# A change to a kernel

A Trainium2 kernel in raw Bass for eight cores. Each change is traced through the code before it is run; then its result is given, and at the end why.

## The inputs

From the reference program:

~~~python
kernel_name = 'mk_sandwich_d1_jaxref_1024_7ab660'
~~~

The reference program's inputs, by name, type and shape, before any split over the cores:

~~~text
L0_attn_x: float32 [8, 2048, 1024]
L0_attn_Wq: float32 [1024, 1024]
L0_attn_bq: float32 [1024]
L0_attn_Wk: float32 [1024, 1024]
L0_attn_bk: float32 [1024]
L0_attn_Wv: float32 [1024, 1024]
L0_attn_bv: float32 [1024]
L0_attn_Wo: float32 [1024, 1024]
L0_attn_bo: float32 [1024]
L0_ffn_ln1_g: float32 [1024]
L0_ffn_ln1_b: float32 [1024]
L0_ffn_ln2_g: float32 [1024]
L0_ffn_ln2_b: float32 [1024]
L0_ffn_Wq: float32 [1024, 1024]
L0_ffn_bq: float32 [1024]
L0_ffn_Wk: float32 [1024, 1024]
L0_ffn_bk: float32 [1024]
L0_ffn_Wv: float32 [1024, 1024]
L0_ffn_bv: float32 [1024]
L0_ffn_Wp: float32 [1024, 1024]
L0_ffn_bp: float32 [1024]
L0_ffn_gate_W: float32 [1024, 8]
L0_ffn_gate_b: float32 [8]
L0_ffn_exp_W1: float32 [8, 1024, 4096]
L0_ffn_exp_b1: float32 [8, 4096]
L0_ffn_exp_W2: float32 [8, 4096, 1024]
L0_ffn_exp_b2: float32 [8, 1024]
~~~

## The kernel

This version passes the check below. Parts that the changes do not touch are left out, as marked.

~~~python
import numpy as np
import ml_dtypes
from contextlib import ExitStack
import concourse.bass as bass
import concourse.mybir as mybir
from concourse.alu_op_type import AluOpType as OP
import concourse.bass_utils as bass_utils
F32 = mybir.dt.float32
BF16 = mybir.dt.bfloat16
I32 = mybir.dt.int32
AF = mybir.ActivationFunctionType
AX = mybir.AxisListType
D = 1024
T = 2048
NT = 16
NKC = 8
NPAIR = 8
NE = 8
LN_EPS = 1e-5
NEG = -1.0e9
UNIT0 = [0, 32, 96, 192]
N_UNIT = 320
CONV = [0, 1, 2, 3, 4, 5, 8, 9, 10, 11, 12, 13]
PACE = [10 * n // 3 for n in range(168)]
RING = 7
GROUPS = [("T", 0, 0, 0, 4), ("K", 0, 0, 0, 8), ("V", 0, 0, 0, 8), ("Q", 0, 0, 0, 8), ("T", 0, 1, 0, 4)]
# ... lines 27 to 42 left out
DONE = {}
# ... lines 44 to 46 left out
    DONE[_k, _a, _s] = _n
    DONE[_k, _a, _s, _i] = _n
N_GROUP = _n
BESIDE = {(0, 0): [("K", 0, 1), ("V", 0, 1), ("Q", 0, 1), ("T", 0, 2)],
# ... lines 51 to 57 left out
TAIL = [("O", 1, 3), ("T", 2, 2), ("L", 2, 2), ("T", 2, 3), ("L", 2, 3)]
COUNT = {"K": 8, "V": 8, "Q": 8, "O": 8, "T": 4, "B": 2, "L": 1}
STEPS = {"K": 8, "V": 8, "Q": 8, "O": 8, "T": 2, "B": 8, "L": 4}
H_SLOT = [[0, 1, 3, 4], [4, 2, 0, 1], [1, 1, 1, 1]]
Q_SLOT = [[2, 0, 1, 3], [3, 4, 2, 0]]
def share(a, qs, k):
    total = sum(COUNT[g[0]] * STEPS[g[0]] for g in BESIDE[a, qs])
    units = 8 * (4 * qs + 4) - 4
    return min(total, total * (k + 1) // units)
def context_step(i):
    return max(i + 2, 5 + i // 2)
NV = 39
TRASH = T
FAR = 1.0e6
def build_nc():
    nc = bass.Bass("TRN2", target_bir_lowering=False)
    def din(name, shape, dt=F32):
        return nc.dram_tensor(name, shape, dt, kind="ExternalInput").ap()
# ... lines 76 to 91 left out
    out_h = nc.dram_tensor("out", [T, D], F32, kind="ExternalOutput").ap()
    x1s_h = nc.dram_tensor("x1s", [T, D], F32, kind="Internal").ap()
    u_h = nc.dram_tensor("u_rows", [T + 128, D], F32, kind="Internal").ap()
    h2_h = nc.dram_tensor("h2_rows", [T + 128, D], BF16, kind="Internal").ap()
    web_h = nc.dram_tensor("web", [(NE - 1) * 6 * 128, 8192], BF16, kind="Internal").ap()
    wb_h = [nc.dram_tensor("wb%d" % i, [128, NKC * D], BF16, kind="Internal").ap() for i in range(5)]
    x_r = x_h.rearrange("(t p) d -> t p d", p=128)
    out_r = out_h.rearrange("(t p) d -> t p d", p=128)
    x1s_r = x1s_h.rearrange("(t p) d -> t p d", p=128)
    with ExitStack() as ctx:
        def sbt(name, shape, dt):
            return ctx.enter_context(nc.sbuf_tensor(name, shape, dt))
        def psb(name, shape, dt):
            return ctx.enter_context(nc.psum_tensor(name, shape, dt))
        def sem(name):
            return ctx.enter_context(nc.semaphore(name))
        identb = sbt("IDB", [128, 128], BF16)[:]
        MASK = sbt("MASK", [128, 128], BF16)
        PPB = sbt("PPB", [128, 80], F32)
        GWSB = sbt("GWSB", [128, 64], BF16)
        GB = sbt("GB", [128, 8], F32)
        LG = sbt("LG", [128, 128], F32)
        ST = sbt("ST", [128, 48], F32)
        XM = sbt("XM", [128, 16], F32)
        XR2 = sbt("XR2", [128, 32], F32)
        att_ctx = ExitStack()
        def sba(name, shape, dt):
            return att_ctx.enter_context(nc.sbuf_tensor(name, shape, dt))
        KT = sba("KT", [128, 16384], BF16)
        VT = sba("VT", [128, 16384], BF16)
        WS = [None, None, None]
        for i in (0, 2, 1):
            WS[i] = sba("WS%d" % i, [128, 8192], BF16)
        SL = [sba("SL%d" % i, [128, 4096], BF16) for i in range(5)]
        PR = [sba("PR%d" % i, [128, 1024], BF16) for i in range(RING)]
        Z = [sba("Z%d" % i, [128, 4096], BF16) for i in range(2)]
        ONE = sba("ONE", [128, 64], BF16)
        RB = sba("RB", [128, 512], F32)
        BOB = sba("BOB", [128, 1024], F32)
        X = [sba("X%d" % i, [128, 1024], F32) for i in range(2)]
        Y = [sba("Y%d" % i, [128, 1024], F32) for i in range(2)]
        att_ctx.close()
        exp_ctx = ExitStack()
        def sbx(name, shape, dt):
            return exp_ctx.enter_context(nc.sbuf_tensor(name, shape, dt))
        UPP = sbx("UPP", [128, 128], BF16)
        ONES = sbx("ONES", [128, 128], BF16)
        RC = sbx("RC", [128, 480], F32)
        B1A = sbx("B1A", [128, 256], F32)
        OH = sbx("OH", [128, 256], F32)
        RW = sbx("RW", [128, 512], F32)
        MB = sbx("MB", [128, 128], BF16)
        SLI = sbx("SLI", [128, 96], I32)
        WIX = sbx("WIX", [128, NV * 6], I32)
        WJX = sbx("WJX", [128, NV * 4], I32)
        BIX = sbx("BIX", [128, NV], I32)
        VOH = sbx("VOH", [128, NV * 8], F32)
        SB = sbx("SB", [128, 192], BF16)
        IOB = sbx("IOB", [128, 192], BF16)
        WF = sbx("WF", [128, 64], F32)
        META = sbx("META", [128, 2 * NV], I32)
# ... lines 153 to 156 left out
        W1C = [W1P[c // 2][:, (c % 2) * 4096:(c % 2) * 4096 + 4096] for c in range(6)] + [w[:] for w in W1S]
        W2C = [W2P[c // 2][:, (c % 2) * 4096:(c % 2) * 4096 + 4096] for c in range(6)] + [w[:] for w in W2S]
        MID = sbx("MID", [128, 2 * 4096], BF16)
        XG = [sbx("XG%d" % i, [128, 1024], BF16) for i in range(4)]
        XT = [sbx("XT%d" % i, [128, 1024], BF16) for i in range(2)]
        YS = [sbx("YS%d" % i, [128, 1024], F32) for i in range(2)]
# ... lines 163 to 168 left out
        cS = psb("cS", [128, 512], F32)
        fb = [psb("fb%d" % i, [128, 512], F32) for i in range(2)]
        banks = [sc[0][:, 0:512], sc[0][:, 512:1024], sc[1][:, 0:512], sc[1][:, 512:1024], cV[:], cS[:], fb[0][:], fb[1][:]]
        XL = [X[tt % 2][:] if tt < 12 else SL[3 + (tt - 12) // 2][:].bitcast(F32)[:, (tt % 2) * 1024:(tt % 2) * 1024 + 1024]
              for tt in range(NT)]
        FX = [W1C[tt // 2].bitcast(F32)[:, (tt % 2) * 1024:(tt % 2) * 1024 + 1024] for tt in range(NT)]
        FU = [W2C[tt // 2].bitcast(F32)[:, (tt % 2) * 1024:(tt % 2) * 1024 + 1024] for tt in range(NT)]
        banksb = [b.bitcast(BF16) for b in banks]
# ... lines 177 to 187 left out
        EPS = ST[:, 24:25]
# ... lines 189 to 197 left out
        METAF = META[:].bitcast(F32)
        AH = [YS[0][:].bitcast(BF16), YS[1][:].bitcast(BF16)]
        HT = B2B[:].bitcast(BF16)[:, 0:32 * NV]
        BV = MID[:, 0:5 * 32 * NV]
        d_const = sem("d_const")
        d_gw = sem("d_gw")
        d_x = [sem("d_x%d" % i) for i in range(4)]
        d_ws = [sem("d_ws%d" % i) for i in range(3)]
        d_wl = [sem("d_wl%d" % i) for i in range(3)]
        d_cw = [sem("d_cw%d" % i) for i in range(5)]
        d_bob = sem("d_bob")
        d_x1s = [sem("d_x1s0"), sem("d_x1s1")]
        d_route = sem("d_route")
        d_zero = sem("d_zero")
        d_cv = [sem("d_cv0"), sem("d_cv1")]
        d_ust = [sem("d_ust0"), sem("d_ust1")]
        d_xl = [sem("d_xl%d" % i) for i in range(4)]
        d_h2 = sem("d_h2")
        d_xg = [sem("d_xg%d" % i) for i in range(4)]
        d_w1 = [sem("d_w1_%d" % i) for i in range(8)]
        d_w2 = [sem("d_w2_%d" % i) for i in range(8)]
# ... lines 219 to 226 left out
        v_z = sem("v_z")
# ... lines 228 to 230 left out
        v_x1 = sem("v_x1")
        v_u = sem("v_u")
# ... lines 233 to 243 left out
        t_f = sem("t_f")
# ... lines 245 to 249 left out
        t_h = sem("t_h")
# ... lines 251 to 256 left out
        s_gelu = sem("s_gelu")
# ... lines 258 to 260 left out
        W_K, W_V, W_Q, W_O = [0, 1], [1, 2], [2, 0], [0, 1]
        XR = [X[0], X[1], Y[0], Y[1]]
        def sp(q):
            q.dma_start(out=identb, in_=identb_h).then_inc(d_const, 16)
            for tt in range(4):
                q.dma_start(out=XR[tt][:], in_=x_r[tt]).then_inc(d_x[tt], 16)
            q.dma_start(out=PPB[:], in_=pp_h).then_inc(d_const, 16)
            q.dma_start(out=MASK[:], in_=mask_h).then_inc(d_const, 16)
            q.dma_start(out=GB[:], in_=gb_h.partition_broadcast(128)).then_inc(d_const, 16)
            for tt in range(4, NT):
                q.wait_ge(v_z, tt - 3)
                q.dma_start(out=XR[tt % 4][:], in_=x_r[tt]).then_inc(d_x[tt % 4], 16)
            q.wait_ge(v_set, 1)
            for k in range(2):
                q.dma_start(out=u_h[TRASH:TRASH + 128, k * 512:(k + 1) * 512], in_=RB[:]).then_inc(d_zero, 16)
            q.dma_start(out=h2_h[TRASH:TRASH + 128, :], in_=RB[:].bitcast(BF16)).then_inc(d_zero, 16)
            q.dma_start(out=BOB[:], in_=abo_h.partition_broadcast(128)).then_inc(d_bob, 16)
            for sl in range(2):
                q.wait_ge(v_z, 13 + sl)
                q.dma_start(out=X[sl][:], in_=x_r[sl]).then_inc(d_x[sl], 16)
            q.wait_ge(d_cw[0], 16)
            q.wait_ge(t_f, DONE["K", 0, 3])
            q.dma_start(out=WS[0][:], in_=wb_h[0]).then_inc(d_wl[0], 16)
            q.wait_ge(d_cw[1], 16)
            q.wait_ge(t_f, DONE["V", 0, 3])
            q.dma_start(out=WS[1][:], in_=wb_h[1]).then_inc(d_wl[1], 16)
            q.wait_ge(d_cw[2], 16)
            q.wait_ge(t_f, DONE["Q", 0, 3])
            q.dma_start(out=WS[2][:], in_=wb_h[2]).then_inc(d_wl[2], 16)
            for tt in range(NT):
                sl = tt % 2
                if tt == 14:
                    q.wait_ge(d_cw[3], 16)
                    q.wait_ge(t_f, DONE["O", 0, 3, 3])
                    q.dma_start(out=WS[0][:], in_=wb_h[3]).then_inc(d_wl[0], 16)
                q.wait_ge(v_x1, tt + 1)
                q.dma_start(out=x1s_r[tt], in_=X[sl][:]).then_inc(d_x1s[sl], 16)
                if 1 <= tt < NT - 1:
                    q.wait_ge(v_z, 16 + tt)
                    q.wait_ge(d_x1s[1 - sl], 16 * ((tt - 1) // 2 + 1))
                    q.dma_start(out=X[1 - sl][:], in_=x_r[tt + 1]).then_inc(d_x[1 - sl], 16)
            q.wait_ge(v_f, DONE["O", 0, 3])
            q.dma_start(out=BOB[:], in_=fbp_h.partition_broadcast(128)).then_inc(d_bob, 16)
            for sl in range(2):
                q.wait_ge(v_z, 31 + sl)
                q.wait_ge(d_x1s[sl], 16 * 8)
                q.dma_start(out=X[sl][:], in_=x1s_r[sl]).then_inc(d_x[sl], 16)
            q.wait_ge(d_cw[4], 16)
            q.wait_ge(t_f, DONE["K", 1, 3])
            q.dma_start(out=WS[1][:], in_=wb_h[4]).then_inc(d_wl[1], 16)
            for tt in range(NT):
                sl = tt % 2
                if tt == 13:
                    q.wait_ge(t_c, 2 * N_UNIT)
                    q.dma_start(out=UPP[:], in_=upper_h).then_inc(d_route, 16)
                    q.dma_start(out=RC[:], in_=rc_h).then_inc(d_route, 16)
                    q.dma_start(out=B1A[:], in_=eb1_h).then_inc(d_route, 16)
                if tt == 8:
                    for k in range(4):
                        q.wait_ge(t_f, DONE["O", 1, k // 2])
                        q.dma_start(out=XL[12 + k], in_=x1s_r[12 + k]).then_inc(d_xl[k], 16)
                q.wait_ge(v_u, tt + 1)
                q.dma_start(out=u_h[tt * 128:(tt + 1) * 128, :], in_=XL[tt]).then_inc(d_ust[sl], 16)
                if 1 <= tt < 11:
                    q.wait_ge(v_z, 32 + tt)
                    q.wait_ge(d_ust[1 - sl], 16 * ((tt - 1) // 2 + 1))
                    q.dma_start(out=X[1 - sl][:], in_=x1s_r[tt + 1]).then_inc(d_x[1 - sl], 16)
                q.wait_ge(v_z, 33 + tt)
                q.dma_start(out=h2_h[tt * 128:(tt + 1) * 128, :],
                            in_=Z[(tt // 4) % 2][:, (tt % 4) * 1024:(tt % 4 + 1) * 1024]).then_inc(d_h2, 16)
            q.wait_ge(t_h, NV * 32)
            for tt in range(NT):
                q.dma_start(out=FX[tt], in_=x1s_r[tt]).then_inc(d_fx, 16)
            q.wait_ge(t_y, NV * 8)
            q.wait_ge(d_add, 16 * NV)
            for tt in range(NT):
                q.dma_start(out=FU[tt], in_=u_h[tt * 128:(tt + 1) * 128, :]).then_inc(d_fu[tt], 16)
            for tt in range(NT):
                q.wait_ge(v_out, tt + 1)
                q.dma_start(out=out_r[tt], in_=FX[tt]).then_inc(d_out, 16)
            q.wait_ge(d_out, 16 * NT)
        def pool(g):
            for tt in range(4):
                g.wait_ge(d_x[tt], 16)
            g.dma_start(out=wslot(0), in_=wsrc(aW["k"])).then_inc(d_ws[0], 16)
            g.dma_start(out=wslot(1), in_=wsrc(aW["v"])).then_inc(d_ws[1], 16)
# ... lines 347 to 371 left out
            def load_first(w_h, chunk, signal, c):
                for h in range(2):
                    g.dma_start(out=chunk[:, h * 2048:(h + 1) * 2048],
                                in_=w_h[c * 256:(c + 1) * 256, :].rearrange("(p h) x -> h p x", h=2)[h]).then_inc(signal, 16)
            def load_pair(v, j, pair, signal):
                at = v * 6 + j
                g.indirect_dma_start(out=pair[:], out_offset=None, in_=web_h,
                                     in_offset=bass.IndirectOffsetOnAxis(ap=WIX[:, at:at + 1], axis=0),
                                     bounds_check=last_row, oob_is_err=False).then_inc(signal, 16)
            def load_f32(v, w_h, c, chunk, signal):
                for h in range(2):
                    at = v * 4 + 2 * (c - 6) + h
                    g.indirect_dma_start(out=chunk[:, h * 2048:(h + 1) * 2048], out_offset=None, in_=w_h,
                                         in_offset=bass.IndirectOffsetOnAxis(ap=WJX[:, at:at + 1], axis=0),
                                         bounds_check=last_f32, oob_is_err=False).then_inc(signal, 16)
            def load_w1(v, c):
                if c == 0 and v <= 7:
                    for k in range(2):
                        g.wait_ge(d_cv[k], 16 * 12 * v)
                if c < 6:
                    g.wait_ge(t_h, (v - 1) * 32 + 4 * c + 8)
                    load_pair(v, c // 2, W1P[c // 2], d_w1[c])
                else:
                    g.wait_ge(t_h, (v - 1) * 32 + 4 * c + 4)
                    load_f32(v, w1_h, c, W1C[c], d_w1[c])
            def load_w2(v, c):
                if c < 6:
                    g.wait_ge(t_y, (v - 1) * 8 + c + 2)
                    load_pair(v, 3 + c // 2, W2P[c // 2], d_w2[c])
                else:
                    g.wait_ge(t_y, (v - 1) * 8 + c + 1)
                    load_f32(v, w2_h, c, W2C[c], d_w2[c])
            def load_b2(v):
                if v >= 1:
                    g.wait_ge(v_y, 2 * v)
                g.indirect_dma_start(out=B2B[:], out_offset=None, in_=eb2_h,
                                     in_offset=bass.IndirectOffsetOnAxis(ap=BIX[:, v:v + 1], axis=0),
                                     bounds_check=last_expert, oob_is_err=False).then_inc(d_b2, 16)
            def gather_x(v):
                if v >= 4:
                    g.wait_ge(t_xt, v - 3)
                g.indirect_dma_start(out=XG[v % 4][:], out_offset=None, in_=h2_h,
                                     in_offset=bass.IndirectOffsetOnAxis(ap=META[:, 2 * v:2 * v + 1], axis=0),
                                     bounds_check=last_token, oob_is_err=False).then_inc(d_xg[v % 4], 16)
            def add_out(v):
                g.wait_ge(v_ys, v + 1)
                if v >= 1:
                    g.wait_ge(d_add, 16 * v)
                g.indirect_dma_start(out=u_h, out_offset=bass.IndirectOffsetOnAxis(ap=META[:, 2 * v:2 * v + 1], axis=0),
                                     in_=YS[v % 2][:], in_offset=None, compute_op=OP.add).then_inc(d_add, 16)
            g.wait_ge(t_c, 2 * N_UNIT)
            g.wait_ge(t_f, DONE["Q", 1, 3])
            for c in range(8):
                if c >= 1:
                    at = c - 1
                    g.wait_ge(d_w1[at if at >= 6 else at // 2 * 2], 64 if at < 6 and at % 2 == 1 else 32)
                load_first(w1_h, W1C[c], d_w1[c if c >= 6 else c // 2 * 2], c)
            g.wait_ge(v_meta, 1)
            g.wait_ge(v_ix, 1)
            g.wait_ge(t_f, N_GROUP)
            g.wait_ge(v_f, N_GROUP)
            for sl in range(2):
                g.wait_ge(d_ust[sl], 16 * 8)
            g.wait_ge(d_h2, 16 * NT)
            g.wait_ge(d_zero, 48)
            for v in range(3):
                gather_x(v)
# ... lines 439 to 455 left out
        def pe(t):
            count = [0]
            def bank():
                g = count[0]
                if g >= 2:
                    t.wait_ge(v_f, g - 1)
                return g % 2
            def closed(i):
                count[0] += 1
                i.then_inc(t_f, 1)
# ... lines 466 to 510 left out
            def bias_row(a):
                t.wait_ge(d_wl[a], 16 * (a + 1))
                t.wait_ge(v_bv, a + 1)
                for ds in range(2):
                    b = bank()
                    for kc in range(NKC):
                        i = t.matmul(out=fb[b][:], lhsT=bvw[:, kc * 128:(kc + 1) * 128],
                                     rhs=WS[W_O[a]][:, kc * 1024 + ds * 512:kc * 1024 + ds * 512 + 512],
                                     start=(kc == 0), stop=(kc == 7))
                        if kc == 7:
                            closed(i)
                        yield
            def logits(s):
                t.wait_ge(d_gw, 16)
                t.wait_ge(v_f, DONE["T", 2, s])
                b = bank()
                for i4 in range(4):
                    for kc in range(NKC):
                        i = t.matmul(out=fb[b][:, i4 * 8:(i4 + 1) * 8],
                                     lhsT=SL[H_SLOT[2][s]][:, kc * 512 + i4 * 128:kc * 512 + i4 * 128 + 128],
                                     rhs=GWSB[:, kc * 8:(kc + 1) * 8], start=(kc == 0), stop=(kc == 7))
                    if i4 == 3:
                        closed(i)
                    yield
            def work(kind, a, s, first=0, n=None):
                if kind == "T":
                    return turn(a, s)
                if kind == "B":
                    return bias_row(a)
                if kind == "L":
                    return logits(s)
                return project(kind, a, s, first, COUNT[kind] if n is None else n)
# ... lines 543 to 623 left out
            def transpose_x(v):
                t.wait_ge(d_xg[v % 4], 16 * (v // 4 + 1))
                if v >= 1:
                    t.wait_ge(s_gelu, (v - 1) * 32 + 29)
                for kc in range(NKC):
                    i = t.transpose(out=banksb[0][:, kc * 128:(kc + 1) * 128], in_=XG[v % 4][:, kc * 128:(kc + 1) * 128],
                                    identity=identb)
                i.then_inc(t_xt, 1)
            def landed(signals, c, v):
                if c >= 6:
                    t.wait_ge(signals[c], 32 * (v + 1))
                elif c % 2 == 0:
                    t.wait_ge(signals[c], 16 * (v + 4))
            transpose_x(0)
            for v in range(NV):
                for hc in range(32):
                    c = hc // 4
                    if hc % 4 == 0:
                        landed(d_w1, c, v)
                    if hc == 0:
                        t.wait_ge(v_xt, v + 1)
                    if hc >= 4:
                        t.wait_ge(s_gelu, v * 32 + hc - 3)
                    elif hc >= 1 and v >= 1:
                        t.wait_ge(s_gelu, (v - 1) * 32 + 29 + hc)
                    for kc in range(NKC):
                        i = t.matmul(out=banks[hc % 4][:, 0:128], lhsT=W1C[c][:, kc * 512 + (hc % 4) * 128:kc * 512 + (hc % 4) * 128 + 128],
                                     rhs=XT[v % 2][:, kc * 128:(kc + 1) * 128], start=(kc == 0), stop=(kc == NKC - 1))
                    i.then_inc(t_h, 1)
                if v + 1 < NV:
                    transpose_x(v + 1)
# ... lines 655 to 658 left out
                for hc in range(32):
                    c = hc // 4
                    if hc % 4 == 0:
                        landed(d_w2, c, v)
                    t.wait_ge(s_gelu, v * 32 + hc + 1)
                    for ds in range(2):
                        i = t.matmul(out=banks[4 + (v % 2) * 2 + ds], lhsT=MID[:, (v % 2) * 4096 + hc * 128:(v % 2) * 4096 + hc * 128 + 128],
# ... lines 666 to 670 left out
        def dve(v):
# ... lines 672 to 675 left out
            def mine(i):
                own[0] += 1
                return i.then_inc(v_own, 1)
            def stats(src, half):
                if half == 0:
                    v.wait_ge(v_own, own[0])
                mine(v.bn_stats(out=bnsc[:, half * 6:half * 6 + 6], in_=src[:, half * 512:(half + 1) * 512]))
            def deviation(second=None):
# ... lines 684 to 689 left out
                else:
# ... lines 691 to 694 left out
                    v.tensor_scalar(out=vw[:, 1:2], in0=mv[n % 2][:, 1:2], scalar1=1.0 + LN_EPS, scalar2=LN_EPS * LN_EPS,
                                    op0=OP.mult, op1=OP.add).then_inc(v_var, 1)
                asked.append([here[0], here[0], second])
            def answered():
                n = len(asked)
                asked[n - 1][1] = here[0]
                v.wait_ge(v_var, n)
                v.wait_ge(s_rd, n)
                return mv[(n - 1) % 2][:, 0:1], rd[(n - 1) % 2]
            def normal(src, m, rr):
                n = tiles[0]
                slab = n // 4
                if slab >= 2 and n % 4 == 0:
                    a, s = (slab - 2) // 4, (slab - 2) % 4
                    v.wait_ge(t_f, DONE["T", a, s])
                    if slab >= 10:
                        v.wait_ge(d_h2, 16 * 4 * (slab - 9))
                v.wait_ge(v_own, own[0])
                v.tensor_scalar(out=Z[slab % 2][:, (n % 4) * 1024:(n % 4 + 1) * 1024], in0=src, scalar1=m, scalar2=rr,
                                op0=OP.subtract, op1=OP.mult).then_inc(v_z, 1)
                tiles[0] += 1
            def rows():
                for tt in range(NT):
                    x = XR[tt % 4]
                    v.wait_ge(d_x[tt % 4], 16 * (tt // 4 + 1))
                    stats(x, 0)
                    yield
# ... lines 722 to 727 left out
                    normal(x[:], *answered())
                    yield
                for tt in range(NT):
                    x, y = X[tt % 2], Y[tt % 2]
                    v.wait_ge(v_f, count[0])
                    stats(y, 0)
                    yield
# ... lines 735 to 740 left out
                    m, r = answered()
                    mine(v.tensor_scalar(out=y[:], in0=y[:], scalar1=m, scalar2=r, op0=OP.subtract, op1=OP.mult))
                    yield
                    v.wait_ge(d_x[tt % 2], 16 * (4 + tt // 2 + 1))
                    v.wait_ge(v_own, own[0])
                    v.tensor_tensor(out=x[:], in0=y[:], in1=x[:], op=OP.add).then_inc(v_x1, 1)
                    tiles[2] += 1
                    yield
                    v.wait_ge(v_x1, tt + 1)
                    stats(x, 0)
                    yield
# ... lines 752 to 755 left out
                    yield
                    yield
                    answered()
                    normal(x[:], XM[:, tt:tt + 1], XR2[:, 2 * tt + 1:2 * tt + 2])
                    v.wait_ge(v_z, tiles[0])
                    mine(v.scalar_tensor_tensor(out=XM[:, tt:tt + 1], in0=XM[:, tt:tt + 1], scalar=-1.0,
                                                in1=XR2[:, 2 * tt:2 * tt + 1], op0=OP.mult, op1=OP.mult))
                    yield
                for tt in range(NT):
                    x, y = XL[tt], Y[tt % 2]
                    if tt < 12:
                        v.wait_ge(d_x[tt % 2], 16 * (12 + tt // 2 + 1))
                    else:
                        v.wait_ge(d_xl[tt - 12], 16)
                    v.wait_ge(v_f, count[0])
                    v.scalar_tensor_tensor(out=x[:], in0=x[:], scalar=XR2[:, 2 * tt:2 * tt + 1], in1=y[:],
                                           op0=OP.mult, op1=OP.add).then_inc(v_u, 1)
                    tiles[2] += 1
                    yield
                    v.wait_ge(v_u, tt + 1)
                    stats(x, 0)
                    yield
# ... lines 778 to 780 left out
                    yield
                    yield
                    yield
                    normal(x[:], *answered())
                    yield
            norms = rows()
            at = [0, 0]
            def advance(k):
                for _ in range(k):
                    tt = at[0]
                    if tt >= 48 or (tt >= 16 and at[1] == 0 and tiles[1] <= tt - 16):
                        return
                    next(norms)
                    at[1] += 1
                    if at[1] == (6 if tt < 16 else 13 if tt < 32 else 7):
                        at[0], at[1] = tt + 1, 0
            def need_normal(n):
                while tiles[0] < n:
                    before = tuple(at)
                    advance(1)
                    assert tuple(at) != before
            def need_rows(n):
                while tiles[2] < n:
                    before = tuple(at)
                    advance(1)
                    assert tuple(at) != before
            def evict(kind, a, s, first, n):
                hs, qsl = SL[H_SLOT[min(a, 2)][s]], SL[Q_SLOT[min(a, 1)][s]]
                if kind == "T":
                    need_normal(16 * a + 4 * s + 4)
                if kind == "B":
                    mine(v.tensor_copy(out=bvw.rearrange("p (c j) -> p c j", j=128),
                                       in_=bv[a].unsqueeze(2).broadcast_to([128, 8, 128])))
                    v.wait_ge(v_own, own[0])
                    v.tensor_copy(out=spare, in_=bv[a][:, 0:1]).then_inc(v_bv, 1)
                for c in range(first, first + n):
# ... lines 817 to 820 left out
                    if kind == "O":
                        tile = a * 16 + 4 * s + c // 2
                        if c % 2 == 0:
                            need_rows(tile - 1)
                            if 2 <= tile < 18:
                                v.wait_ge(v_x1, tile - 1)
                            if tile >= 18:
                                v.wait_ge(v_u, tile - 17)
                        y = Y[tile % 2][:, (c % 2) * 512:(c % 2) * 512 + 512]
                        bo = BOB[:, (c % 2) * 512:(c % 2) * 512 + 512]
# ... lines 831 to 865 left out
            def work(kind, a, s, first=0, n=None):
                return evict(kind, a, s, first, COUNT[kind] if n is None else n)
            def divide(a, qs, p):
                pair = a * 32 + qs * 8 + p
                v.wait_ge(s_rs, pair + 1)
                v.tensor_tensor(out=SL[Q_SLOT[a][qs]][:, p * 512:(p + 1) * 512], in0=cV[:], in1=RB[:], op=OP.mult).then_inc(v_c, 1)
# ... lines 872 to 911 left out
            def cube(x):
                return x.rearrange("p (t e) -> p t e", e=8)
# ... lines 914 to 924 left out
            def choose(logits, top, hot):
                mine(v.reduce_max(out=top, in_=logits, axis=AX.X))
                v.wait_ge(v_own, own[0])
                mine(v.tensor_tensor(out=wk, in0=logits, in1=over(top), op=OP.is_equal))
                v.wait_ge(v_own, own[0])
                mine(v.scalar_tensor_tensor(out=wk, in0=wk, scalar=-16.0, in1=each(iota8), op0=OP.mult, op1=OP.add))
                v.wait_ge(v_own, own[0])
                mine(v.tensor_reduce(out=km, in_=wk, axis=AX.X, op=OP.min))
                v.wait_ge(v_own, own[0])
                mine(v.tensor_tensor(out=hot, in0=wk, in1=over(km), op=OP.is_equal))
                v.wait_ge(v_own, own[0])
# ... lines 936 to 974 left out
            mine(v.tensor_scalar(out=SLI[:, 64:96], in0=SLI[:, 0:32], scalar1=7, scalar2=None, op0=OP.logical_shift_right))
            v.wait_ge(v_own, own[0])
            mine(v.tensor_copy(out=SB[:, 0:64], in_=SLI[:, 32:96]))
            for sl in range(2):
                v.wait_ge(d_ust[sl], 16 * 8)
            v.wait_ge(d_h2, 16 * NT)
            v.wait_ge(v_own, own[0])
            for k in range(2):
                mine(v.tensor_tensor(out=AH[k].rearrange("p (j q) -> p j q", q=128),
# ... lines 984 to 1045 left out
            def first_bias(n):
                b1t = B1T[:].rearrange("p (h e) -> p h e", e=8)
                if n >= 1:
                    v.wait_ge(v_b1, n)
                mine(v.tensor_tensor(out=b1t, in0=B1A[:].rearrange("p (h e) -> p h e", e=8),
                                     in1=VOH[:, n * 8:(n + 1) * 8].unsqueeze(1).broadcast_to([128, 32, 8]), op=OP.mult))
                v.wait_ge(v_own, own[0])
                if n >= 2:
                    v.wait_ge(s_gelu, (n - 1) * 32)
                v.reduce_sum(out=B1V[n % 2][:], in_=b1t, axis=AX.X).then_inc(v_b1, 1)
            def tokens(n):
                v.wait_ge(t_xt, n + 1)
                if n >= 2:
                    v.wait_ge(t_h, (n - 1) * 32)
                for kc in range(NKC):
                    i = v.tensor_scalar(out=XT[n % 2][:, kc * 128:(kc + 1) * 128], in0=banksb[0][:, kc * 128:(kc + 1) * 128],
                                        scalar1=ln_g[1][:, kc:kc + 1], scalar2=ln_b[1][:, kc:kc + 1], op0=OP.mult, op1=OP.add)
                i.then_inc(v_xt, 1)
# ... lines 1064 to 1096 left out
        def act(s):
            own = [0]
            def mine(i):
                own[0] += 1
                return i.then_inc(s_own, 1)
# ... lines 1102 to 1120 left out
            def invert(a, qs, p):
                pair = a * 32 + qs * 8 + p
                s.wait_ge(t_c, a * N_UNIT + UNIT0[qs] + (p + 1) * (4 * qs + 4))
                if pair >= 1:
                    s.wait_ge(v_c, pair)
                else:
                    s.wait_ge(d_zero, 48)
                mine(s.activation(out=RB[:], in_=cS[:], func=AF.Ln))
                s.wait_ge(s_own, own[0])
                s.activation(out=RB[:], in_=RB[:], func=AF.Exp, scale=-1.0).then_inc(s_rs, 1)
            s.wait_ge(v_set, 3)
            answer(-1)
            for a in range(2):
                late = []
                for qs in range(4):
                    nkt = 4 * qs + 4
                    for p in range(NPAIR):
                        for kt in range(nkt):
# ... lines 1139 to 1143 left out
                            s.activation(out=PR[u % RING][:].rearrange("p (h c) -> p h c", h=2)[:, :, j * 128:512],
                                         in_=sc[u % 2][:].rearrange("p (h c) -> p h c", h=2)[:, :, j * 128:512],
                                         func=AF.Exp).then_inc(s_exp, 1)
                            if kt == nkt - 1:
                                late.append((UNIT0[qs] + p * nkt + context_step(kt), qs, p))
# ... lines 1149 to 1158 left out
            s.wait_ge(s_own, own[0])
            s.activation(out=RW[:, 336:352], in_=RW[:, 496:512], func=AF.Exp, scale=-1.0).then_inc(s_gate, 1)
            for n in range(NV):
                s.wait_ge(v_b1, n + 1)
                for hc in range(32):
                    s.wait_ge(t_h, n * 32 + hc + 1)
                    if n >= 2 and hc == 0:
                        s.wait_ge(t_y, (n - 1) * 8)
                    s.activation(out=MID[:, (n % 2) * 4096 + hc * 128:(n % 2) * 4096 + hc * 128 + 128], in_=banks[hc % 4][:, 0:128], func=AF.Gelu,
                                 bias=B1V[n % 2][:, hc:hc + 1]).then_inc(s_gelu, 1)
            s.wait_ge(d_fx, 16 * NT)
            for tt in range(NT):
                s.wait_ge(v_fin, tt + 1)
# ... lines 1172 to 1176 left out
                s.wait_ge(s_own, own[0])
                s.activation(out=FX[tt], in_=FX[tt], func=AF.Identity, bias=RW[:, 96 + tt:97 + tt]).then_inc(s_fin, 1)
        block = ctx.enter_context(nc.Block())
        @block.tensor
        def _(eng):
            pe(eng)
        @block.vector
        def _(eng):
            dve(eng)
        @block.scalar
        def _(eng):
            act(eng)
        @block.gpsimd
        def _(eng):
            pool(eng)
        @block.sync
        def _(eng):
            sp(eng)
    return nc
_NC_CACHE = None
def kernel(**inputs):
    global _NC_CACHE
    if _NC_CACHE is None:
        _NC_CACHE = build_nc()
# ... lines 1201 to 1245 left out
~~~

## The check

Each version is built for the chip and then run in the instruction-level simulator with its race detector on. The run must end, and the outputs must be finite and agree with the reference within bounds. A version can fail by a data race, a semaphore race, a deadlock, NaN or inf, wrong values, a read of memory that it has not written, or a refusal by the build. The simulator fills memory that was never written with NaN and refuses most reads of bytes that still belong to an earlier tile.

## Change 1, to the kernel above

~~~diff
--- before.py
+++ after.py
@@ -60,6 +60,10 @@
 STEPS = {"K": 8, "V": 8, "Q": 8, "O": 8, "T": 2, "B": 8, "L": 4}
 H_SLOT = [[0, 1, 3, 4], [4, 2, 0, 1], [1, 1, 1, 1]]
 Q_SLOT = [[2, 0, 1, 3], [3, 4, 2, 0]]
+ROOM = [["X0", "X1", "W0", "W1", "W2", "W3", "X0", "X1", "W0", "W1", "X0", "X1", "S0", "S1", "S2", "S3"],
+        ["X0", "X1", "V0", "V1", "V2", "V3", "W0", "W1", "W2", "W3", "X0", "X1", "S0", "S1", "S2", "S3"]]
+def turns(a, tt):
+    return sum(r == ROOM[a][tt] for r in ([] if a == 0 else ROOM[0]) + ROOM[a][:tt + 1])
 def share(a, qs, k):
     total = sum(COUNT[g[0]] * STEPS[g[0]] for g in BESIDE[a, qs])
     units = 8 * (4 * qs + 4) - 4
@@ -169,8 +173,14 @@
         cS = psb("cS", [128, 512], F32)
         fb = [psb("fb%d" % i, [128, 512], F32) for i in range(2)]
         banks = [sc[0][:, 0:512], sc[0][:, 512:1024], sc[1][:, 0:512], sc[1][:, 512:1024], cV[:], cS[:], fb[0][:], fb[1][:]]
-        XL = [X[tt % 2][:] if tt < 12 else SL[3 + (tt - 12) // 2][:].bitcast(F32)[:, (tt % 2) * 1024:(tt % 2) * 1024 + 1024]
-              for tt in range(NT)]
+        part = lambda w, i: w[:].bitcast(F32)[:, i * 1024:(i + 1) * 1024]
+        room = [{"X0": X[0][:], "X1": X[1][:]}, {"X0": X[0][:], "X1": X[1][:]}]
+        for k in range(4):
+            for a in range(2):
+                room[a]["W%d" % k] = part(WS[2], k)
+                room[a]["V%d" % k] = part(WS[0], k)
+                room[a]["S%d" % k] = part(SL[3 * a + k // 2], k % 2)
+        XA = [[room[a][r] for r in ROOM[a]] for a in range(2)]
         FX = [W1C[tt // 2].bitcast(F32)[:, (tt % 2) * 1024:(tt % 2) * 1024 + 1024] for tt in range(NT)]
         FU = [W2C[tt // 2].bitcast(F32)[:, (tt % 2) * 1024:(tt % 2) * 1024 + 1024] for tt in range(NT)]
         banksb = [b.bitcast(BF16) for b in banks]
@@ -206,13 +216,13 @@
         d_wl = [sem("d_wl%d" % i) for i in range(3)]
         d_cw = [sem("d_cw%d" % i) for i in range(5)]
         d_bob = sem("d_bob")
-        d_x1s = [sem("d_x1s0"), sem("d_x1s1")]
+        rooms = ["X0", "X1"] + [r + str(k) for r in "VWS" for k in range(4)]
+        d_in = {r: sem("d_in" + r) for r in rooms}
+        d_back = {r: sem("d_back" + r) for r in rooms}
         d_route = sem("d_route")
         d_zero = sem("d_zero")
         d_cv = [sem("d_cv0"), sem("d_cv1")]
-        d_ust = [sem("d_ust0"), sem("d_ust1")]
-        d_xl = [sem("d_xl%d" % i) for i in range(4)]
-        d_h2 = sem("d_h2")
+        d_h2 = [sem("d_h2_%d" % i) for i in range(4)]
         d_xg = [sem("d_xg%d" % i) for i in range(4)]
         d_w1 = [sem("d_w1_%d" % i) for i in range(8)]
         d_w2 = [sem("d_w2_%d" % i) for i in range(8)]
@@ -275,59 +285,80 @@
                 q.dma_start(out=u_h[TRASH:TRASH + 128, k * 512:(k + 1) * 512], in_=RB[:]).then_inc(d_zero, 16)
             q.dma_start(out=h2_h[TRASH:TRASH + 128, :], in_=RB[:].bitcast(BF16)).then_inc(d_zero, 16)
             q.dma_start(out=BOB[:], in_=abo_h.partition_broadcast(128)).then_inc(d_bob, 16)
-            for sl in range(2):
-                q.wait_ge(v_z, 13 + sl)
-                q.dma_start(out=X[sl][:], in_=x_r[sl]).then_inc(d_x[sl], 16)
+            def bring(a, tt):
+                r = ROOM[a][tt]
+                n = turns(a, tt)
+                if n >= 2:
+                    q.wait_ge(d_back[r], 16 * (n - 1))
+                q.dma_start(out=XA[a][tt], in_=(x_r if a == 0 else x1s_r)[tt]).then_inc(d_in[r], 16)
+            for tt in range(2):
+                q.wait_ge(v_z, 13 + tt)
+                bring(0, tt)
             q.wait_ge(d_cw[0], 16)
             q.wait_ge(t_f, DONE["K", 0, 3])
             q.dma_start(out=WS[0][:], in_=wb_h[0]).then_inc(d_wl[0], 16)
+            q.wait_ge(t_f, DONE["Q", 0, 3])
+            for tt in range(2, 6):
+                bring(0, tt)
             q.wait_ge(d_cw[1], 16)
             q.wait_ge(t_f, DONE["V", 0, 3])
             q.dma_start(out=WS[1][:], in_=wb_h[1]).then_inc(d_wl[1], 16)
-            q.wait_ge(d_cw[2], 16)
-            q.wait_ge(t_f, DONE["Q", 0, 3])
-            q.dma_start(out=WS[2][:], in_=wb_h[2]).then_inc(d_wl[2], 16)
             for tt in range(NT):
-                sl = tt % 2
                 if tt == 14:
                     q.wait_ge(d_cw[3], 16)
                     q.wait_ge(t_f, DONE["O", 0, 3, 3])
                     q.dma_start(out=WS[0][:], in_=wb_h[3]).then_inc(d_wl[0], 16)
                 q.wait_ge(v_x1, tt + 1)
-                q.dma_start(out=x1s_r[tt], in_=X[sl][:]).then_inc(d_x1s[sl], 16)
-                if 1 <= tt < NT - 1:
-                    q.wait_ge(v_z, 16 + tt)
-                    q.wait_ge(d_x1s[1 - sl], 16 * ((tt - 1) // 2 + 1))
-                    q.dma_start(out=X[1 - sl][:], in_=x_r[tt + 1]).then_inc(d_x[1 - sl], 16)
+                q.dma_start(out=x1s_r[tt], in_=XA[0][tt]).then_inc(d_back[ROOM[0][tt]], 16)
+                if tt in (3, 4, 5, 6):
+                    q.wait_ge(v_z, 16 + tt - 2)
+                    bring(0, tt + 3)
+                if tt in (8, 9):
+                    q.wait_ge(v_z, 16 + tt - 1)
+                    bring(0, tt + 2)
+                    q.wait_ge(t_f, DONE["O", 0, 1])
+                    bring(0, tt + 4)
+                if tt == 11:
+                    q.wait_ge(v_z, 16 + 10)
+                    for k in range(4):
+                        q.wait_ge(d_back["W%d" % k], 32 if k < 2 else 16)
+                    q.wait_ge(d_cw[2], 16)
+                    q.dma_start(out=WS[2][:], in_=wb_h[2]).then_inc(d_wl[2], 16)
+                    q.wait_ge(t_f, DONE["O", 0, 2])
+                    bring(0, 14)
+                    bring(0, 15)
             q.wait_ge(v_f, DONE["O", 0, 3])
             q.dma_start(out=BOB[:], in_=fbp_h.partition_broadcast(128)).then_inc(d_bob, 16)
-            for sl in range(2):
-                q.wait_ge(v_z, 31 + sl)
-                q.wait_ge(d_x1s[sl], 16 * 8)
-                q.dma_start(out=X[sl][:], in_=x1s_r[sl]).then_inc(d_x[sl], 16)
+            for tt in range(NT):
+                q.wait_ge(d_back[ROOM[0][tt]], 16 * turns(0, tt))
+            q.wait_ge(v_z, 32)
+            for tt in range(2):
+                bring(1, tt)
             q.wait_ge(d_cw[4], 16)
             q.wait_ge(t_f, DONE["K", 1, 3])
             q.dma_start(out=WS[1][:], in_=wb_h[4]).then_inc(d_wl[1], 16)
+            q.wait_ge(t_f, DONE["V", 1, 3])
+            q.wait_ge(t_f, DONE["Q", 1, 3])
+            for tt in range(2, 10):
+                bring(1, tt)
             for tt in range(NT):
-                sl = tt % 2
                 if tt == 13:
                     q.wait_ge(t_c, 2 * N_UNIT)
                     q.dma_start(out=UPP[:], in_=upper_h).then_inc(d_route, 16)
                     q.dma_start(out=RC[:], in_=rc_h).then_inc(d_route, 16)
                     q.dma_start(out=B1A[:], in_=eb1_h).then_inc(d_route, 16)
+                q.wait_ge(v_u, tt + 1)
+                q.dma_start(out=u_h[tt * 128:(tt + 1) * 128, :], in_=XA[1][tt]).then_inc(d_back[ROOM[1][tt]], 16)
+                if tt in (3, 4):
+                    q.wait_ge(v_z, 33 + tt - 3)
+                    bring(1, tt + 7)
                 if tt == 8:
                     for k in range(4):
                         q.wait_ge(t_f, DONE["O", 1, k // 2])
-                        q.dma_start(out=XL[12 + k], in_=x1s_r[12 + k]).then_inc(d_xl[k], 16)
-                q.wait_ge(v_u, tt + 1)
-                q.dma_start(out=u_h[tt * 128:(tt + 1) * 128, :], in_=XL[tt]).then_inc(d_ust[sl], 16)
-                if 1 <= tt < 11:
-                    q.wait_ge(v_z, 32 + tt)
-                    q.wait_ge(d_ust[1 - sl], 16 * ((tt - 1) // 2 + 1))
-                    q.dma_start(out=X[1 - sl][:], in_=x1s_r[tt + 1]).then_inc(d_x[1 - sl], 16)
+                        bring(1, 12 + k)
                 q.wait_ge(v_z, 33 + tt)
                 q.dma_start(out=h2_h[tt * 128:(tt + 1) * 128, :],
-                            in_=Z[(tt // 4) % 2][:, (tt % 4) * 1024:(tt % 4 + 1) * 1024]).then_inc(d_h2, 16)
+                            in_=Z[(tt // 4) % 2][:, (tt % 4) * 1024:(tt % 4 + 1) * 1024]).then_inc(d_h2[tt // 4], 16)
             q.wait_ge(t_h, NV * 32)
             for tt in range(NT):
                 q.dma_start(out=FX[tt], in_=x1s_r[tt]).then_inc(d_fx, 16)
@@ -421,6 +452,9 @@
                                      in_=YS[v % 2][:], in_offset=None, compute_op=OP.add).then_inc(d_add, 16)
             g.wait_ge(t_c, 2 * N_UNIT)
             g.wait_ge(t_f, DONE["Q", 1, 3])
+            for k in range(4):
+                g.wait_ge(d_back["V%d" % k], 16)
+                g.wait_ge(d_back["W%d" % k], 48 if k < 2 else 32)
             for c in range(8):
                 if c >= 1:
                     at = c - 1
@@ -430,9 +464,10 @@
             g.wait_ge(v_ix, 1)
             g.wait_ge(t_f, N_GROUP)
             g.wait_ge(v_f, N_GROUP)
-            for sl in range(2):
-                g.wait_ge(d_ust[sl], 16 * 8)
-            g.wait_ge(d_h2, 16 * NT)
+            for tt in range(NT):
+                g.wait_ge(d_back[ROOM[1][tt]], 16 * turns(1, tt))
+            for k in range(4):
+                g.wait_ge(d_h2[k], 64)
             g.wait_ge(d_zero, 48)
             for v in range(3):
                 gather_x(v)
@@ -624,7 +659,7 @@
             def transpose_x(v):
                 t.wait_ge(d_xg[v % 4], 16 * (v // 4 + 1))
                 if v >= 1:
-                    t.wait_ge(s_gelu, (v - 1) * 32 + 29)
+                    t.wait_ge(s_gelu, (v - 1) * 32 + 20)
                 for kc in range(NKC):
                     i = t.transpose(out=banksb[0][:, kc * 128:(kc + 1) * 128], in_=XG[v % 4][:, kc * 128:(kc + 1) * 128],
                                     identity=identb)
@@ -642,12 +677,12 @@
                         landed(d_w1, c, v)
                     if hc == 0:
                         t.wait_ge(v_xt, v + 1)
-                    if hc >= 4:
-                        t.wait_ge(s_gelu, v * 32 + hc - 3)
-                    elif hc >= 1 and v >= 1:
-                        t.wait_ge(s_gelu, (v - 1) * 32 + 29 + hc)
+                    if hc % 4 == 0 and hc >= 16:
+                        t.wait_ge(s_gelu, v * 32 + hc - 12)
+                    elif hc % 4 == 0 and v >= 1:
+                        t.wait_ge(s_gelu, (v - 1) * 32 + hc + 20)
                     for kc in range(NKC):
-                        i = t.matmul(out=banks[hc % 4][:, 0:128], lhsT=W1C[c][:, kc * 512 + (hc % 4) * 128:kc * 512 + (hc % 4) * 128 + 128],
+                        i = t.matmul(out=banks[c % 4][:, (hc % 4) * 128:(hc % 4) * 128 + 128], lhsT=W1C[c][:, kc * 512 + (hc % 4) * 128:kc * 512 + (hc % 4) * 128 + 128],
                                      rhs=XT[v % 2][:, kc * 128:(kc + 1) * 128], start=(kc == 0), stop=(kc == NKC - 1))
                     i.then_inc(t_h, 1)
                 if v + 1 < NV:
@@ -708,7 +743,7 @@
                     a, s = (slab - 2) // 4, (slab - 2) % 4
                     v.wait_ge(t_f, DONE["T", a, s])
                     if slab >= 10:
-                        v.wait_ge(d_h2, 16 * 4 * (slab - 9))
+                        v.wait_ge(d_h2[slab - 10], 64)
                 v.wait_ge(v_own, own[0])
                 v.tensor_scalar(out=Z[slab % 2][:, (n % 4) * 1024:(n % 4 + 1) * 1024], in0=src, scalar1=m, scalar2=rr,
                                 op0=OP.subtract, op1=OP.mult).then_inc(v_z, 1)
@@ -728,7 +763,7 @@
                     normal(x[:], *answered())
                     yield
                 for tt in range(NT):
-                    x, y = X[tt % 2], Y[tt % 2]
+                    x, y = XA[0][tt], Y[tt % 2]
                     v.wait_ge(v_f, count[0])
                     stats(y, 0)
                     yield
@@ -741,9 +776,9 @@
                     m, r = answered()
                     mine(v.tensor_scalar(out=y[:], in0=y[:], scalar1=m, scalar2=r, op0=OP.subtract, op1=OP.mult))
                     yield
-                    v.wait_ge(d_x[tt % 2], 16 * (4 + tt // 2 + 1))
+                    v.wait_ge(d_in[ROOM[0][tt]], 16 * turns(0, tt))
                     v.wait_ge(v_own, own[0])
-                    v.tensor_tensor(out=x[:], in0=y[:], in1=x[:], op=OP.add).then_inc(v_x1, 1)
+                    v.tensor_tensor(out=x, in0=y[:], in1=x, op=OP.add).then_inc(v_x1, 1)
                     tiles[2] += 1
                     yield
                     v.wait_ge(v_x1, tt + 1)
@@ -756,19 +791,16 @@
                     yield
                     yield
                     answered()
-                    normal(x[:], XM[:, tt:tt + 1], XR2[:, 2 * tt + 1:2 * tt + 2])
+                    normal(x, XM[:, tt:tt + 1], XR2[:, 2 * tt + 1:2 * tt + 2])
                     v.wait_ge(v_z, tiles[0])
                     mine(v.scalar_tensor_tensor(out=XM[:, tt:tt + 1], in0=XM[:, tt:tt + 1], scalar=-1.0,
                                                 in1=XR2[:, 2 * tt:2 * tt + 1], op0=OP.mult, op1=OP.mult))
                     yield
                 for tt in range(NT):
-                    x, y = XL[tt], Y[tt % 2]
-                    if tt < 12:
-                        v.wait_ge(d_x[tt % 2], 16 * (12 + tt // 2 + 1))
-                    else:
-                        v.wait_ge(d_xl[tt - 12], 16)
+                    x, y = XA[1][tt], Y[tt % 2]
+                    v.wait_ge(d_in[ROOM[1][tt]], 16 * turns(1, tt))
                     v.wait_ge(v_f, count[0])
-                    v.scalar_tensor_tensor(out=x[:], in0=x[:], scalar=XR2[:, 2 * tt:2 * tt + 1], in1=y[:],
+                    v.scalar_tensor_tensor(out=x, in0=x, scalar=XR2[:, 2 * tt:2 * tt + 1], in1=y[:],
                                            op0=OP.mult, op1=OP.add).then_inc(v_u, 1)
                     tiles[2] += 1
                     yield
@@ -781,7 +813,7 @@
                     yield
                     yield
                     yield
-                    normal(x[:], *answered())
+                    normal(x, *answered())
                     yield
             norms = rows()
             at = [0, 0]
@@ -808,6 +840,10 @@
                 hs, qsl = SL[H_SLOT[min(a, 2)][s]], SL[Q_SLOT[min(a, 1)][s]]
                 if kind == "T":
                     need_normal(16 * a + 4 * s + 4)
+                if kind == "T" and a == 1 and s >= 2:
+                    need_normal(26 + 2 * s)
+                    for k in range(2):
+                        v.wait_ge(d_back[ROOM[0][8 + 2 * s + k]], 16 * turns(0, 8 + 2 * s + k))
                 if kind == "B":
                     mine(v.tensor_copy(out=bvw.rearrange("p (c j) -> p c j", j=128),
                                        in_=bv[a].unsqueeze(2).broadcast_to([128, 8, 128])))
@@ -975,9 +1011,10 @@
             mine(v.tensor_scalar(out=SLI[:, 64:96], in0=SLI[:, 0:32], scalar1=7, scalar2=None, op0=OP.logical_shift_right))
             v.wait_ge(v_own, own[0])
             mine(v.tensor_copy(out=SB[:, 0:64], in_=SLI[:, 32:96]))
-            for sl in range(2):
-                v.wait_ge(d_ust[sl], 16 * 8)
-            v.wait_ge(d_h2, 16 * NT)
+            for tt in range(NT):
+                v.wait_ge(d_back[ROOM[1][tt]], 16 * turns(1, tt))
+            for k in range(4):
+                v.wait_ge(d_h2[k], 64)
             v.wait_ge(v_own, own[0])
             for k in range(2):
                 mine(v.tensor_tensor(out=AH[k].rearrange("p (j q) -> p j q", q=128),
@@ -1164,7 +1201,7 @@
                     s.wait_ge(t_h, n * 32 + hc + 1)
                     if n >= 2 and hc == 0:
                         s.wait_ge(t_y, (n - 1) * 8)
-                    s.activation(out=MID[:, (n % 2) * 4096 + hc * 128:(n % 2) * 4096 + hc * 128 + 128], in_=banks[hc % 4][:, 0:128], func=AF.Gelu,
+                    s.activation(out=MID[:, (n % 2) * 4096 + hc * 128:(n % 2) * 4096 + hc * 128 + 128], in_=banks[hc // 4 % 4][:, (hc % 4) * 128:(hc % 4) * 128 + 128], func=AF.Gelu,
                                  bias=B1V[n % 2][:, hc:hc + 1]).then_inc(s_gelu, 1)
             s.wait_ge(d_fx, 16 * NT)
             for tt in range(NT):
~~~

### Trace

1. Hunks, in order.
- `ROOM`, `turns`: a named room for each tile of the two residual passes, and a running use count per room.
- `XA` replaces `XL`: X0/X1, W0-3 = quarters of WS[2], V0-3 = quarters of WS[0], S0-3 = SL[0], SL[1] (a=0) or SL[3], SL[4] (a=1).
- Semaphores: `d_in`, `d_back` per room, `d_h2` in four; `d_x1s`, `d_ust`, `d_xl` go.
- SP: `bring`, new load points, WS[2] reload moved to `tt == 11`, layer-1 loads into V/W/X/S.
- Pool: waits on V and W rooms before the first expert loads, then on all rooms and `d_h2`.
- PE experts: `transpose_x` waits for 20 instead of 29; the first matmul moves from bank `hc % 4` columns 0:128 to bank `c % 4` columns `(hc % 4) * 128`, with waits only where `hc % 4 == 0`.
- DVE: `normal`, the rows and routing use the new names; T of layer 1 with s >= 2 gets extra waits.
- ACT: Gelu reads bank `hc // 4 % 4`, columns `(hc % 4) * 128`.

2. Room counts. X0 in layer 0 holds tiles 0, 6, 10, so the counts are 1, 2, 3; in layer 1 tiles 0 and 10 give 4 and 5. W0 holds 2, 8, then layer-1 tile 6: 1, 2, 3. W2 gives 1, 2. The pool's 48 for W0/W1, 32 for W2/W3 and 16 for V match.

3. Is a room overwritten before its last reader in layer 0? At tt=3, `q.wait_ge(v_z, 16 + tt - 2)` is 17, so tile 0 is normalised, and `bring(0, 6)` waits `d_back["X0"]` >= 16. At tt=5, 19 covers tile 2 before W0 takes tile 8. At tt=8, 23 covers tile 6, and X0's `d_back` must be 32. At tt=11, 26 covers tile 9 in W1, and all four W stores are awaited before `wb_h[2]` lands in WS[2]. Those waits close the layer-0 reuse.

4. S rooms in layer 0: SL[0] holds `Q_SLOT[0][1]`, read by O(0,1); `bring(0, 12)` follows `DONE["O", 0, 1]`. SL[1] holds the queries of qs=2, and `bring(0, 14)` follows `DONE["O", 0, 2]`. The next writers are `H_SLOT[1][2] = 0` and `H_SLOT[1][3] = 1`. `need_normal(26 + 2 * s)` gives 30 and 32, and `d_back` for 12/13 or 14/15 is awaited. Each `normal` there is followed by `v.wait_ge(v_z, tiles[0])`, so the reads have completed too.

5. Layer 1: `bring(1, 0)` follows waits for every layer-0 store, so `x1s` is written in DRAM, and `v_z` >= 32. V rooms follow `DONE["Q", 1, 3]`, W rooms `DONE["V", 1, 3]`. `bring(1, 10)` at tt=3 waits v_z 33 and X0's 64; tt=4 does the same for X1. SL[3] and SL[4] follow O(1,0) and O(1,1).

6. Could the moved loads deadlock? WS[2] now waits for `v_x1` 12 and `v_z` 26, and V(1,0) needs it; layer-1 tile 2 now waits for Q(1,3). Both depend on the group order in `BESIDE` and the added groups, which are left out. O(1,x) already needs WS[1] loaded after K(1,3), so a similar ordering existed. No verdict rests here.

7. Does the pool overwrite a tile still being normalised? Its stores are awaited, but `normal` reads after `v_u`. `d_back["W3"]` >= 32 means tile 9's u store was issued, and SP passed `v_z` 33+8 before that, so tiles 2 to 8 are normalised. Tile 9 sits in the last quarter of WS[2], at 92 to 96 KiB past KT's start. The printed expert tensors before the weights total about 11.2 KiB; W1 chunks are 64 KiB. The placement lines are left out; if W1 comes first it ends near 75 KiB, inside WS[0]. The later loads follow `N_GROUP` and all `d_h2` waits. No printed overlap remains.

8. Semaphores: each reuse of `d_in` follows a `d_back` wait, itself after `v_x1` or `v_u`, which follows the earlier `d_in` wait. The four `d_h2` sums wait for the full 64. About 23 semaphores are added. The printed totals give no sign of passing the 256 on the core, of which some are reserved.

9. Expert banks, v=0. PE: hc=0 writes bank 0 columns 0:128, then `i.then_inc(t_h, 1)`. hc=1 has `hc % 4 == 1`, so neither `if hc % 4 == 0 and hc >= 16` nor its `elif` issues a wait; its eight matmuls write bank 0 columns 128:256. hc=2 and 3 do likewise in bank 0.

ACT: `s.wait_ge(t_h, n * 32 + hc + 1)` is 1 for hc=0, so the Gelu reads `banks[0][:, 0:128]` as soon as hc=0 finishes. Does anything hold PE's hc=1 until that Gelu is done, or hold the Gelu until hc=3 is done? PE's only waits there are at hc=0 (`landed`, `v_xt`). ACT's wait remains per hc, not per group of four. Nothing orders the two.

Both touch bank 0 on all 128 partitions, at different columns. The Trainium skill's PSUM page states that two engines on one bank and quadrant collide even at disjoint columns, that the hardware does not arbitrate, and that guarding goes by bank and not by address.

10. Did the old code have this? hc=0 used bank 0, hc=1 bank 1, and hc=4 returned to bank 0 only after `t.wait_ge(s_gelu, v * 32 + hc - 3)` = 1. PE and ACT were never in one bank together. The removed waits were exactly that guard.

11. A middle trip: v=5, hc=17 writes bank 0 columns 128:256; hc=16's wait was `s_gelu` >= 164, which freed hc 0 to 3 of that bank. The Gelu of hc=16 needs only t_h 177 and again runs beside hc=17. The last trip, hc=31, shares bank 3 with the Gelus of hc=28 to 30. So the pattern recurs in all 39 tiles.

12. Bytes themselves: columns are disjoint, and bank reuse after four chunks is guarded. At v >= 1, hc=0 waits `(v-1)*32+20`, freeing hc 16 to 19 in bank 0; hc=12 waits for 32, freeing bank 3. `transpose_x` waits for 20 likewise, and `v_xt` orders the token reads of bank 0 before hc=0. `start=(kc == 0)` clears bits of the bank, but earlier column groups are already closed, so their data stays. Values would be right if collisions were ignored.

13. Weighing: the residual-room rewrite closes on printed waits apart from the hidden group order. The fault that stands is the PSUM bank shared by PE writes and ACT reads, unordered from the first expert tile's hc=1. The forecast is a data race reported as a bank conflict on `banks[0]` between the first-layer matmul and the Gelu.

Verdict before the run: it fails with a data race (chance of passing: 24 in 100).

### Result

The version failed with a data race.

~~~text
PsumBankConflict: PSUM bank conflict (core 0): Activation READ(sc0) and the earlier PE WRITE(sc0) both use PSUM bank 0, partitions 0-31, and nothing orders them: the earlier instruction is PE instruction #7045 and engine Activation is only synchronized with PE instructions through #7024.
Prior Instruction I-8838 :  PE Matmult out=[dt.float32@sc0_set+384:[[1024, 128], [1, 128]]] in=[dt.bfloat16@XT0_set+512:[[1024, 128], [1, 128]], dt.bfloat16@W1P0_set+2432:[[8192, 128], [1, 128]]] start_tensor_calc=False stop_tensor_calc=False tile_size=(128, 128) tile_position=(0, 0) 
Current Instruction I-29108 : ACT Activation out=[dt.bfloat16@MID_set:[[8192, 128], [1, 128]]] in=[dt.float32@sc0_set:[[1024, 128], [1, 128]], dt.float32@B1V0_set:[[32, 128], [1, 1]], 1, 0] func=ActivationFunctionType.Gelu  update:S[s_gelu]++1
~~~

## Trying a fix

Step 9 found this: the message's write at `sc0` + 384 is hc=3, kc=4. It lies 21 matmuls after hc=0's last, so #7045 against #7024 shows the hc=0 Gelu waiting for hc=0 alone. It should wait for the chunk's fourth group.

~~~diff
--- before.py
+++ after.py
@@ -1199,5 +1199,6 @@
                 s.wait_ge(v_b1, n + 1)
                 for hc in range(32):
-                    s.wait_ge(t_h, n * 32 + hc + 1)
+                    if hc % 4 == 0:
+                        s.wait_ge(t_h, n * 32 + hc + 4)
                     if n >= 2 and hc == 0:
                         s.wait_ge(t_y, (n - 1) * 8)
~~~

Each Gelu now starts after PE has closed its bank, and PE's printed waits keep the bank until four Gelus are done. No cycle appears: PE at hc=16 needs `s_gelu` 4, which needs only `t_h` 4, and the transposes need 20, which needs `t_h` 20. The room rewrite ran before this fault, so little of it is still untried. The main risk is a later fault in left-out lines that this one hid. Chance of passing: 91 in 100.

The patched version passed the check.

The run confirms that the patched version passes the check; it was not run on a chip. The patch cures the fault: one wait per four `hc` is enough, because ACT issues its Gelus in order and the first of them holds back the other three. It gives up only the overlap of a Gelu with later matmuls of its own bank, which was the hazard. The larger bank groups and the room changes stay, and the printed code shows no other place to mend.

## Why change 1 failed

The rule comes from the message and the Trainium skill's PSUM page: a TensorE write against a ScalarE read in one bank and quadrant raises an error and spoils reads, even at disjoint columns, when the two overlap in time. Before the change `banks[hc % 4]` protected the early Gelu. On a chip the Gelu could therefore read wrong data and the run end with that error; the version was not run there.

The trace in hindsight. The forecast was right, and step 9 decided it.

Step 10 is false at "The removed waits were exactly that guard": at v=0 the old code had no wait at hc=1 to 3 either, and `banks[hc % 4]` kept them in other banks. The old waits alone would leave the new layout unordered.

Step 6 and the placement in step 7 rested on left-out lines. The patched version keeps every room change and passed, so the build and the simulator result settle the doubts about deadlock, space and room overlap there. No second fault showed.

To carry over. When a change packs several matmul outputs into one PSUM bank, check that every read by another engine is ordered against every write in the same bank and quadrant, because engines must be kept apart by bank and quadrant, not by columns. Here the reader waits for the last group in the bank and the next writer for the last reader; a writer that waits for each read before its next group would be ordered too.
